# A change to a kernel

A Trainium2 kernel in raw Bass. Each change is traced through the code before it is run; then its result is given, and at the end why.

## The inputs

From the reference program:

~~~python
kernel_name = 'mk_sandwich_d1_jaxref_r4_2e3101'
~~~

The reference program's inputs, by name, type and shape:

~~~text
L0_attn_x: float32 [2, 1024, 1024]
L0_attn_Wq: float32 [1024, 1024]
L0_attn_Wk: float32 [256, 1024]
L0_attn_Wv: float32 [256, 1024]
L0_attn_Wo: float32 [1024, 1024]
L0_ffn_gate_Wq: int32 [2752, 512]
L0_ffn_up_Wq: int32 [2752, 512]
L0_ffn_down_Wq: int32 [1024, 1376]
L0_ffn_gate_scale: float32 [2752, 16]
L0_ffn_gate_zero: float32 [2752, 16]
L0_ffn_up_scale: float32 [2752, 16]
L0_ffn_up_zero: float32 [2752, 16]
L0_ffn_down_scale: float32 [1024, 43]
L0_ffn_down_zero: float32 [1024, 43]
~~~

## The kernel

This version passes the check below. Parts that the changes do not touch are left out, as marked.

~~~python
import numpy as np
import concourse.bass as bass
from concourse import mybir
from contextlib import ExitStack
F32 = mybir.dt.float32
F16 = mybir.dt.float16
BF16 = mybir.dt.bfloat16
I32 = mybir.dt.int32
ACT = mybir.ActivationFunctionType
ALU = mybir.AluOpType
AX = mybir.AxisListType
P = 128
BATCH, T, E = 2, 1024, 1024
TOK = BATCH * T
NT = TOK // P
NC = E // P
HEADS, KVH, DH = 32, 8, 32
GQ = HEADS // KVH
UT = T // P
QW = GQ * P
HALF = DH // 2
GW = 2 * P
NPAIR = HEADS // 8 + 1
TB = 512
NTB = TOK // TB
INTER = 2752
GROUPS, GROUP_I = INTER // 256, 256
LASTW = (INTER - GROUPS * GROUP_I) // 2
EPS = 1e-5
XS = 1024.0
FS = 512.0
QS = 2.0 ** -24
MS = 2.0 ** 15
HS = 2.0 ** -45
SV, SK, SQ, SO, SG, SU, SD = 0, 1, 2, 6, 7, 8, 9
NSCALE = 10
REGION = 7 * UT * NC * P
MASKED = -3.0e38
def wait(eng, sem, value):
    if isinstance(value, int) and value <= 0:
        return
    eng.wait_ge(sem, value)
def apart(eng, sem):
    eng.sem_inc(sem, 1)
def loop(eng, first, last, body):
    body(first)
    if last - first > 1:
# ... lines 48 to 54 stand in the diff
        ps = lambda n, s, d: ctx.enter_context(nc.psum_tensor("a_" + n, s, d))
        sem = lambda n: ctx.enter_context(nc.semaphore("a_" + n))
        whl = [K.weights[:, g, :, :, :] for g in range(N_GROUPS)]
        wraw = sb("wraw", [P, 2, NC * GW], F32)
        xin = sb("xin", [P, 3, E], F32)
        tab = sb("tab", [P, 3, T], F32)
        ra = sb("ra", [P, 2, 2, TB], F32)
        rb = sb("rb", [P, 2, 2, TB], F32)
        rhl = sb("rhl", [P, 2, 2, 2, TB], F16)
        ident32 = sb("ident32", [P, P], F32)
        zs = sb("zs", [P, 2, 344], F32)
# ... lines 66 to 72 stand in the diff
        st6 = sb("st6", [P, 2, 2, 6], F32)
        mv = sb("mv", [P, 2, 2], F32)
        ve = sb("ve", [P, 2], F32)
        sd = sb("sd", [P, 2], F32)
        rs = sb("rs", [P, 2], F32)
        XP = ps("xp", [P, NC, P], F32)
        VP = [ps(f"vp{i}", [P, TB], F32) for i in range(2)]
        PR = [[ps(f"pr{i}{h}", [P, TB], F32) for h in range(2)] for i in range(2)]
        x_in = [sem(f"x_in{i}") for i in range(3)]
        w_in = [sem(f"w_in{i}") for i in range(2)]
        tab_in, z_in = sem("tab_in"), sem("z_in")
# ... lines 84 to 90 stand in the diff
        p_mm, r_mul, r_add, r_hi, r_lo = (sem(n) for n in ("p_mm", "r_mul", "r_add", "r_hi", "r_lo"))
        r_out = [sem("r_out0"), sem("r_out1")]
        xv = x.rearrange("(n p) e -> n p e", p=P)
        block = ctx.enter_context(nc.Block())
        def pairs():
            return [(k, k // NPAIR, k % NPAIR) for k in range(NTB * NPAIR)]
# ... lines 97 to 102 stand in the diff
            else:
                eng.wait_ge(lo_pool, g - 1)
        @block.sync
        def _(sp):
            def load_x(n):
                wait(sp, tr_ok, n - 2)
                sp.dma_start(xin[:, n % 3, :], xv[n]).then_inc(x_in[n % 3], 16)
            def load_w(g):
# ... lines 111 to 117 stand in the diff
                    src = wo[:, (g - N_GROUPS) * NC * GW:(g - N_GROUPS + 1) * NC * GW]
                sp.dma_start(wraw[:, g % 2, :], src).then_inc(w_in[g % 2], 16)
            def load_z(i):
                wait(sp, z_used, i // 2)
                sp.dma_start(zs[:, i % 2, :], szs[i]).then_inc(z_in, 16)
            def store(k, t, j):
                sp.wait_ge(r_lo, k + 1)
                dram = K.k_dram if j == 0 else K.q_dram
                row = 0 if j == 0 else (j - 1) * GW
                for half in range(2):
                    for hl in range(2):
                        dst = dram[hl, row:row + GW, t * TB:(t + 1) * TB]
                        dst = dst.rearrange("(h x d) n -> h x d n", x=2, d=HALF)[:, half, :, :]
                        sp.dma_start(dst, rhl[:, k % 2, half, hl, :]).then_inc(r_out[k % 2], 16)
            load_x(0)
            load_w(0)
# ... lines 134 to 141 stand in the diff
            load_x(5)
            for k, t, j in pairs():
                if k < 2:
                    load_w(k + 4)
                elif k < 6:
                    load_w(k + 4)
                elif k < 12:
                    load_z(k - 6)
                n = next_tile(k)
                if n is not None and n + 2 < NT:
                    load_x(n + 2)
                store(k, t, j)
            for i in range(2):
                sp.wait_ge(r_out[i], 64 * NTB * NPAIR // 2)
        @block.gpsimd
        def _(pool):
            nc.gpsimd.memset(ident32[:], 0.0).then_inc(const_ok, 1)
            nc.gpsimd.memset(K.ident[:], 0.0).then_inc(const_ok, 1)
            nc.gpsimd.memset(K.identb[:], 0.0).then_inc(const_ok, 1)
            nc.gpsimd.memset(K.maskb[:], 0.0).then_inc(const_ok, 1)
            pool.wait_ge(const_ok, 4)
            for m in (ident32, K.ident, K.identb):
                nc.gpsimd.affine_select(out=m[:], in_=m[:], compare_op=ALU.not_equal, fill=1.0, base=0,
# ... lines 165 to 184 stand in the diff
                if k + 3 < N_GROUPS:
                    low(k + 3)
# ... lines 187 to 196 stand in the diff
            def link(ins):
                links[0] += 1
                ins.then_inc(chain, 1)
                dve.wait_ge(chain, links[0])
            def statistics(n):
                i, k = n % 3, n % 2
                dve.wait_ge(x_in[i], (n // 3 + 1) * 16)
                for h in range(2):
                    nc.vector.bn_stats(st6[:, k, h, :], xin[:, i, h * 512:(h + 1) * 512]).then_inc(stats, 1)
                dve.wait_ge(stats, n * 3 + 2)
                nc.vector.bn_aggr(mv[:, k, :], st6[:, k, :, :]).then_inc(stats, 1)
                dve.wait_ge(stats, n * 3 + 3)
                nc.vector.tensor_scalar(ve[:, k:k + 1], mv[:, k, 1:2], EPS, None, ALU.add).then_inc(var_ok, 1)
            def normalise(n):
                i, k = n % 3, n % 2
                dve.wait_ge(std_ok, n + 1)
                nc.vector.reciprocal(rs[:, k:k + 1], sd[:, k:k + 1]).then_inc(rstd_ok, 1)
                dve.wait_ge(rstd_ok, n + 1)
                nc.vector.tensor_scalar(xin[:, i, :], xin[:, i, :], mv[:, k, 0:1], rs[:, k:k + 1],
                                        ALU.subtract, ALU.mult).then_inc(xn_ok, 1)
            def low(n):
                dve.wait_ge(hi_ok, n + 1)
                nc.vector.tensor_tensor(K.xT[:, 1, :, n * P:(n + 1) * P], XP[:], K.xT[:, 0, :, n * P:(n + 1) * P],
                                        ALU.subtract).then_inc(lo_ok, 1)
            def greatest(g):
                dve.wait_ge(w_in[g % 2], (g // 2 + 1) * 16)
# ... lines 223 to 231 stand in the diff
                                        ALU.mult, ALU.add).then_inc(sc_ok, 1)
                link(nc.vector.tensor_scalar(K.inv[:, a:b].bitcast(I32), ebits[:, a:b], float(14 << 23), None,
                                             ALU.subtract))
            def weight_low(g):
                dve.wait_ge(w_hi, g + 1)
                nc.vector.scalar_tensor_tensor(whl[g][:, 1, :, :], wraw[:, g % 2, :].rearrange("p (c n) -> p c n", c=NC),
                                               K.sc[:, g:g + 1], whl[g][:, 0, :, :], ALU.mult, ALU.subtract)\
                    .then_inc(lo_dve, 1)
            def rotate(k, t):
                if k == 0:
                    dve.wait_ge(tab_in, 16)
                dve.wait_ge(p_mm, k + 1)
                wait(dve, r_lo, k - 1)
                t0 = t % 2 * TB
                for out, half, first in ((ra, 0, 1), (rb, 1, 0)):
                    src = PR[k % 2][half][:, None, :].broadcast_to([P, 2, TB])
                    nc.vector.tensor_tensor(out[:, k % 2, :, :], src, tab[:, first:first + 2, t0:t0 + TB], ALU.mult)\
                        .then_inc(r_mul, 1)
            def ffn_bound(m):
                dve.wait_ge(z_in, 32 * (m + 1))
                nc.vector.scalar_tensor_tensor(zab[:], zs[:, 1, :], -1.0, zs[:, 1, :], ALU.mult, ALU.max)\
                    .then_inc(z_step, 1)
                dve.wait_ge(z_step, 2 * m + 1)
                nc.vector.scalar_tensor_tensor(zab[:], zab[:], 15.0, zs[:, 0, :], ALU.add, ALU.mult)\
                    .then_inc(z_step, 1)
                dve.wait_ge(z_step, 2 * m + 2)
                nc.vector.tensor_reduce(own[:, SG + m:SG + m + 1], zab[:], AX.X, ALU.max, apply_absolute_value=True)\
                    .then_inc(rest_max, 1)
                dve.wait_ge(rest_max, m + 1)
                dve.sem_inc(z_used, 1)
# ... lines 262 to 284 stand in the diff
                    statistics(n)
                if k + 3 < N_GROUPS + N_WO:
                    greatest(k + 3)
# ... lines 288 to 303 stand in the diff
            nc.vector.tensor_scalar(tmp1[:, 4:5], K.inv[:, SV:SV + 1], 2.0 ** 14, None, ALU.mult)
            nc.vector.tensor_scalar(tmp1[:, 5:6], K.inv[:, SG:SG + 1], 2.0 ** 17, None, ALU.mult)
            nc.vector.tensor_scalar(tmp2[:, 1:2], K.inv[:, SU:SU + 1], 2.0 ** 18, None, ALU.mult)
            nc.vector.tensor_scalar(K.k_gate[:], K.inv[:, SG:SG + 1], 2.0 / FS, None, ALU.mult)
            nc.vector.tensor_scalar(K.sc_gu[:], K.sc[:, SG:SU + 1], 0.5, None, ALU.mult)
            link(nc.vector.tensor_scalar(K.k_h[:], K.sc[:, SG:SG + 1], HS * 2.0 * XS / FS, None, ALU.mult))
            nc.vector.tensor_scalar(K.k_score[:], tmp1[:, 0:4], tmp2[:, 0:1], None, ALU.mult)
            nc.vector.tensor_tensor(K.k_att[:], tmp1[:, 4:5], K.inv[:, SO:SO + 1], ALU.mult)
            link(nc.vector.tensor_tensor(K.k_y[:], tmp1[:, 5:6], tmp2[:, 1:2], ALU.mult))
            link(nc.vector.tensor_tensor(K.k_y[:], K.k_y[:], K.inv[:, SD:SD + 1], ALU.mult))
        @block.scalar
        def _(act):
            def deviation(n):
                k = n % 2
                act.wait_ge(var_ok, n + 1)
                wait(act, rstd_ok, n - 1)
                nc.scalar.activation(sd[:, k:k + 1], ve[:, k:k + 1], ACT.Sqrt, scale=XS ** -2).then_inc(std_ok, 1)
# ... lines 321 to 326 stand in the diff
                nc.scalar.activation(whl[g][:, 0, :, :], raw, ACT.Copy, scale=K.sc[:, g:g + 1]).then_inc(w_hi, 1)
                if g >= 2:
                    act.wait_ge(w_hi, g + 1)
                    nc.scalar.activation(raw, raw, ACT.Copy, scale=K.sc[:, g:g + 1]).then_inc(w_scaled, 1)
            def values(n):
                act.wait_ge(v_mm, n + 1)
                nc.scalar.activation(K.vals[:, n, :], VP[n % 2][:, 0:GW], ACT.Copy, scale=QS).then_inc(v_out, 1)
            def rotated_high(k):
                act.wait_ge(r_add, k + 1)
# ... lines 336 to 351 stand in the diff
            for k, t, j in pairs():
                n = next_tile(k)
                if n is not None:
                    deviation(n)
                if k + 3 < N_GROUPS:
                    weight_high(k + 3)
                rotated_high(k)
                if n is not None:
                    high(n)
                if j == 4 and t + 1 < NTB:
                    for n in range(4 * t + 4, 4 * t + 8):
# ... lines 363 to 369 stand in the diff
                for c in range(NC):
                    last = nc.tensor.transpose(XP[:, c, :], xin[:, n % 3, c * P:(c + 1) * P], ident32[:])
                last.then_inc(tr_ok, 1)
            def values(n):
                pe.wait_ge(lo_ok, n + 1)
                wait(pe, v_out, n - 1)
                if n == 0:
                    wait_group(pe, 0)
                for c in range(NC):
                    for a, b in ((0, 0), (0, 1), (1, 0)):
                        last = nc.tensor.matmul(VP[n % 2][:, 0:GW], K.xT[:, a, c, n * P:(n + 1) * P], whl[0][:, b, c, :],
                                                start=(c == 0 and a == b), stop=(c == NC - 1 and a == 1))
                last.then_inc(v_mm, 1)
# ... lines 383 to 406 stand in the diff
                if j == 4 and t + 1 < NTB:
                    for n in range(4 * t + 4, 4 * t + 8):
                        values(n)
UNITS, BB, QB = 2 * KVH, 36, 6
HB = QB // 2
NQ = BB // QB
NQUADS = UNITS * NQ
MAX_LEAD = NQ + 2
RING, ST_RING, M_RING = 2 * QB, 3, 3
def base(l):
    return l * (l + 1) // 2
def tile_of(s):
    l = 0
    while base(l + 1) <= s:
        l += 1
    return l
def key_tile(s):
    l = tile_of(s)
    return l if s == base(l) else s - base(l) - 1
def blocks_of(g):
    if not 0 <= g < NQUADS:
        return []
    return [(g * QB + i, g // NQ, g % NQ * QB + i) for i in range(QB)]
def unit_maxed(g):
    u, q = divmod(g + MAX_LEAD, NQ)
    return u if q == NQ - 1 and 0 <= u < UNITS else None
def phase_attention(nc, K, wo):
    with ExitStack() as ctx:
        sb = lambda n, s, d: ctx.enter_context(nc.sbuf_tensor("b_" + n, s, d))
        ps = lambda n, s, d: ctx.enter_context(nc.psum_tensor("b_" + n, s, d))
        sem = lambda n: ctx.enter_context(nc.semaphore("b_" + n))
        qst = sb("qst", [P, 3, GQ, T], F16)
        kst = sb("kst", [P, 3, T], F16)
        ones = sb("ones", [P, DH], F32)
        mpart = sb("mpart", [P, GQ, UT, UT], F32)
        negm = sb("negm", [P, GQ * UT], F32)
        maug = sb("maug", [P, 2, GQ * UT], F16)
        mrow = sb("mrow", [2 * GQ * UT, P], F16)
        den32 = sb("den32", [P, 32], F32)
        rden32 = sb("rden32", [P, 32], F32)
        p32 = K.work[:, 0:RING * QW].rearrange("p (r n) -> p r n", r=RING)
        cu = K.work[:, RING * QW:RING * QW + 2 * T].rearrange("p (b n) -> p b n", b=2)
# ... lines 449 to 453 left out
        const_ok, wo_in = sem("const_ok"), sem("wo_in")
# ... lines 455 to 464 left out
        def context_of(u, half):
            return K.ctxT[:, :, u % 2, half, u // 2, :]
        def by_tile(ap):
            return ap.rearrange("p (n q) -> p n q", q=P)
        def wo_chunk(g):
            u, q = divmod(g, NQ)
            return u - 4 if q == 3 and 4 <= u < 4 + NC else None
# ... lines 472 to 475 left out
        def _(sp):
            def load(u):
                wait(sp, st_done, (u - 2) * BB)
                r, b = u // 2, u % 2
                for row, hl in ((0, 0), (DH, 1), (2 * DH, 0)):
                    src = K.q_dram[hl, r * P:(r + 1) * P, b * T:(b + 1) * T].rearrange("(h d) n -> d h n", h=GQ)
                    sp.dma_start(qst[row:row + DH, u % 3, :, :], src).then_inc(ld_in[u % 3], 16)
# ... lines 483 to 496 left out
            def spread(u):
# ... lines 498 to 501 left out
                for h in range(GQ):
                    src = K.den_dram[u:u + 1, h * T:(h + 1) * T]
                    sp.dma_start(rden[h * DH:(h + 1) * DH, :], src.partition_broadcast(DH)).then_inc(d_in, 16)
# ... lines 505 to 508 left out
            sp.dma_start(K.wo_raw, wo.rearrange("p (c n) -> p c n", c=NC)).then_inc(wo_in, 16)
# ... lines 510 to 519 left out
        def _(pe):
            pe.wait_ge(const_ok, 3)
# ... lines 522 to 543 left out
            def weigh(G, u, s):
# ... lines 545 to 554 left out
                for x, lhs in ((0, v), (1, ones[:])):
# ... lines 556 to 586 left out
        def _(act):
# ... lines 588 to 606 left out
            def high(u):
                act.wait_ge(norm_ok, u + 1)
                nc.scalar.activation(context_of(u, 0), by_tile(cu[:, u % 2, :]), ACT.Copy).then_inc(c_hi, 1)
            for g in range(FIRST, LAST + 5):
# ... lines 611 to 621 left out
                if q == 0 and 0 < u <= UNITS:
                    high(u - 1)
                c = wo_chunk(g)
                if c is not None:
                    act.wait_ge(wo_in, 16)
                    wait(act, wo_lo, c)
                    nc.scalar.activation(K.wohl[:, c, 0, :], K.wo_raw[:, c, :], ACT.Copy, scale=K.sc[:, SO:SO + 1])\
                        .then_inc(wo_hi, 1)
        @block.vector
        def _(dve):
            dve.wait_ge(const_ok, 3)
            def block_max(G, u, s):
# ... lines 634 to 637 left out
                nc.vector.tensor_reduce(mpart[:, :, l, s - base(l)], M[G % M_RING][:].rearrange("p (h c) -> p h c", h=GQ),
                                        AX.X, ALU.max).then_inc(m_red, 1)
            def unit_max(u):
                dve.wait_ge(m_red, (u + 1) * BB)
                nc.vector.tensor_reduce(negm[:], mpart[:].rearrange("p h t k -> p (h t) k"), AX.X, ALU.max,
# ... lines 643 to 645 left out
                nc.vector.tensor_scalar(maug[:, 0, :], negm[:], 1.0 / MS, None, ALU.mult).then_inc(maug_hi, 1)
                dve.wait_ge(maug_hi, u + 1)
                nc.vector.scalar_tensor_tensor(maug[:, 1, :], negm[:], 1.0 / MS, maug[:, 0, :], ALU.mult, ALU.subtract)\
# ... lines 649 to 653 left out
            for g in range(FIRST, LAST + 4):
# ... lines 655 to 666 left out
                if c is not None:
                    dve.wait_ge(wo_hi, c + 1)
                    nc.vector.scalar_tensor_tensor(K.wohl[:, c, 1, :], K.wo_raw[:, c, :], K.sc[:, SO:SO + 1],
                                                   K.wohl[:, c, 0, :], ALU.mult, ALU.subtract).then_inc(wo_lo, 1)
        @block.gpsimd
        def _(pool):
            nc.gpsimd.memset(kst[96:98, :, :], MS).then_inc(const_ok, 1)
            pool.wait_ge(const_ok, 1)
            nc.gpsimd.memset(ones[:], 1.0).then_inc(const_ok, 1)
            nc.gpsimd.memset(mpart[:], MASKED).then_inc(const_ok, 1)
# ... lines 677 to 681 left out
            def normalise(u):
                pool.wait_ge(d_in, (u + 1) * 64)
                pool.wait_ge(cu_ok, (u + 1) * 4)
                nc.gpsimd.tensor_tensor(cu[:, u % 2, :], cu[:, u % 2, :], rden[:], ALU.mult).then_inc(norm_ok, 1)
# ... lines 686 to 689 left out
            for g in range(0, LAST + 5):
# ... lines 691 to 694 left out
                if q == 0 and 0 < u <= UNITS:
                    normalise(u - 1)
# ... lines 697 to 703 left out
ITEMS = (1, 3, 0, 2)
# ... lines 705 to 710 left out
def phase_tail(nc, K, x, x1_dram, gu_q, gu_sz, down_q, down_sz, h_dram, out):
    with ExitStack() as ctx:
        sb = lambda n, s, d: ctx.enter_context(nc.sbuf_tensor("d_" + n, s, d))
        ps = lambda n, s, d: ctx.enter_context(nc.psum_tensor("d_" + n, s, d))
        sem = lambda n: ctx.enter_context(nc.semaphore("d_" + n))
# ... lines 716 to 719 left out
        ident32 = sb("ident32", [P, P], F32)
# ... lines 721 to 727 left out
        const_ok = sem("const_ok")
# ... lines 729 to 740 left out
        def x_of(p, first, last, x):
            return K.X[:, p, first - 1:last - 1, x, :, :].rearrange("p m c q -> p m (c q)")
# ... lines 743 to 746 left out
        weights = lambda ap: ap.rearrange("p (j x c n) -> p j x c n", j=N_PROD, x=2, c=NC // 2)
# ... lines 748 to 753 left out
        packed = lambda ap: ap.bitcast(I32).rearrange("p (j n) -> p j n", j=4)
        scales = lambda ap: ap.bitcast(F32).rearrange("p (j n) -> p j n", j=4)
        halves = lambda ap: ap.bitcast(I32).rearrange("p (r n) -> p r n", r=2)
# ... lines 757 to 761 left out
        gsz_of = lambda c: scales(gap(28, 36) if c == 0 else (gsz0, gsz1)[c % 2])
# ... lines 763 to 772 left out
        dnib = kb(wos, 24, 28).bitcast(I32)
# ... lines 774 to 777 left out
        dq = [ap.bitcast(I32) for ap in (gq0, gq1, rest[:, 0:2 * E], rest[:, 2 * E:4 * E])]
# ... lines 779 to 789 left out
        ZT = [PS[:, 4 + 2 * i:6 + 2 * i, :].rearrange("p h n -> p (h n)").rearrange("p (c q) -> p c q", c=NC) for i in range(2)]
# ... lines 791 to 809 left out
        def _(sp):
# ... lines 811 to 813 left out
            def load_chunk(c):
# ... lines 815 to 817 left out
                if c == 1:
                    sp.wait_ge(y_mm, NT)
                elif c == 2:
# ... lines 821 to 825 left out
                if c == 2:
                    sp.wait_ge(zt_mm, NT)
                for q in range(4):
                    src = gu_sz.rearrange("(j q) n -> q j n", q=4)[q, :, 2 * o:2 * o + 4 * n]
                    sp.dma_start(gsz_of(c)[q * 32:(q + 1) * 32, :, 0:4 * n], src.partition_broadcast(32)).then_inc(z_in[k], 16)
            def load_down(g):
# ... lines 832 to 834 left out
                elif g < D_RING:
# ... lines 836 to 841 left out
                elif g >= D_RING:
                    sp.wait_ge(d_mul, 2 * (g - D_RING + 1))
                for q in range(w // 32):
                    src = down_sz[g * 4 + q:g * 4 + q + 1].rearrange("a x n -> (a x) n")
                    sp.dma_start(dsz[k][q * 32:(q + 1) * 32, :, :], src.partition_broadcast(32)).then_inc(dz_in[k], 16)
            def store(e):
# ... lines 848 to 851 left out
                for half in range(2):
                    n = half * T + b * TB
                    sp.dma_start(h_dram[c, 0:w, :, n:n + TB], hh[e % 2][half][0:w, :, :]).then_inc(h_out[e % 2], 16)
            def load_h(tb, place, signal):
                first, last, space = PLACES[tb % 2][place]
                for a, b, n in ((first, min(last, 2 * GROUPS), P), (max(first, 2 * GROUPS), last, LASTW)):
                    for x in range(2 if a < b else 0):
                        src = h_dram[a:b, 0:n, x, tb * TB:(tb + 1) * TB].rearrange("c p n -> p c n")
                        sp.dma_start(space[0:n, a - first:b - first, x, :], src).then_inc(signal, 16)
# ... lines 861 to 866 left out
            for i in range(NT):
                if i == NT - 1:
# ... lines 869 to 871 left out
                if i + 2 < NT:
                    load(i + 2)
            for c in range(CHUNKS - 1):
                if c + 2 < CHUNKS:
                    load_chunk(c + 2)
                elif c + 2 == CHUNKS:
# ... lines 878 to 908 left out
            for i in range(NT):
# ... lines 910 to 914 left out
                sp.wait_ge(*((o_ok, i + 1) if i < NT - 1 else (o_last, 1)))
                sp.dma_start(outv[i], z[:, i % 2, :]).then_inc(o_out[i % 2], 16)
                if i + 2 < NT:
                    load_res(i + 2)
            for k in range(2):
                sp.wait_ge(o_out[k], 16 * NT // 2)
        @block.tensor
        def _(pe):
            pe.wait_ge(const_ok, 2)
            def transposes(i):
                pe.wait_ge(zn_ok, i + 1)
                wait(pe, zt_out, i - 1)
                for c in range(NC):
                    j0 = c % 4 * 2 * P + c // 4
                    last = nc.tensor.transpose(ZT[i % 2][:, c, :], zn[:, i % 2, j0:j0 + 2 * P - 1:2], ident32[:])
                last.then_inc(zt_mm, 1)
            def product(e, j):
# ... lines 932 to 935 left out
                if e == 0 and j in OPENS:
                    pe.wait_ge(y_out, NT - 1 + BANK[j] // 2)
                elif e == 1 and j == 0:
                    pe.wait_ge(zt_out, NT)
                    pe.wait_ge(x_lo_dve, UT)
                elif e == 1 and j == 3:
# ... lines 942 to 944 left out
                elif j == 1:
                    wait(pe, g2_ok, e - 1)
                    wait(pe, w_ok, 3 * e - 4)
                elif j == 2:
                    wait(pe, t_ok, e - 1)
                elif j == 3:
                    pe.wait_ge(m2_ok, e + 1)
                elif j == 4:
                    pe.wait_ge(u_ok, e + 1)
                elif j == 5:
# ... lines 955 to 957 left out
                for k in range(NC // 2):
                    for a, x in ((0, 0), (0, 1), (1, 0)):
                        last = nc.tensor.matmul(bank(e, j)[0:w, :], wc[c % 2][:, j, a, k, 0:w],
                                                K.X[:, 4 * b:4 * b + 4, FACTOR[j], x, k, :],
                                                start=(j in OPENS and k == 0 and a == x), stop=(k == NC // 2 - 1 and a == 1),
                                                skip_group_check=True)
                last.then_inc(mm, 1)
            def down(i, c):
# ... lines 966 to 973 left out
                elif c == 0:
# ... lines 975 to 978 left out
                elif i % 4 == 0:
# ... lines 980 to 989 left out
            for i in range(NT):
                wait(pe, y_out, i - 1)
                for c in range(NC):
                    for a, b in ((0, 0), (0, 1), (1, 0)):
                        for h in range(2):
                            last = nc.tensor.matmul(Y[i % 2][:, h * 512:(h + 1) * 512], K.ctxT[:, i // 2, i % 2, a, c, :],
                                                    K.wohl[:, c, b, h * 512:(h + 1) * 512],
                                                    start=(c == 0 and a == b), stop=(c == NC - 1 and a == 1))
# ... lines 998 to 1000 left out
            for e in range(N_E):
                for j in range(N_PROD):
                    if e == 0 and j == 4:
                        transposes(NT - 1)
# ... lines 1005 to 1015 left out
            for i in range(4, NT):
                for c in range(CHUNKS):
                    down(i, c)
        def split(c, j):
            w = width(c)
            if j in SUM_OF:
                q = SUM_OF[j]
                src, ready = wsum_of(c)[:, q % 2, 0:4 * w], (w_sum, 5 * c + q + 1)
            else:
                k = 0 if j == 1 else 3
                src, ready = wf_of(c)[:, k, 0:4 * w], (w_mul, 4 * c + ITEMS.index(k) + 1)
            src = src.rearrange("p (j i) -> p j i", j=4)
            return [wc[c % 2][:, j, x, :, 0:w] for x in range(2)], src, ready
        @block.scalar
        def _(act):
            act.wait_ge(const_ok, 3)
            def normalise(i):
                act.wait_ge(var_ok, i + 1)
                wait(act, rs_ok, 2 * i - 1)
                nc.scalar.activation(sd[:, 0:1], ve[:], ACT.Sqrt, bias=EPS).then_inc(std_ok, 1)
                act.wait_ge(nb_ok, i + 1)
                wait(act, x1_out[i % 2], i // 2 * 16)
                nc.scalar.activation(x1[:, i % 2, :], Y[i % 2][:], ACT.Identity, bias=nb[:], scale=rs[:, 0:1])\
                    .then_inc(y_out, 1)
            def deviation(i):
                act.wait_ge(stats, 6 * i + 6)
                wait(act, rs2_ok, i)
                nc.scalar.activation(sd[:, 1:2], mv[:, 1, 1:2], ACT.Sqrt, bias=eps2[:], scale=FS ** -2).then_inc(std2_ok, 1)
# ... lines 1044 to 1052 left out
            def x_high(p, part):
# ... lines 1054 to 1058 left out
                elif part == 0:
# ... lines 1060 to 1063 left out
            def high(c, j):
                (hi, _), src, ready = split(c, j)
                act.wait_ge(*ready)
                wait(act, mm, 2 * N_PROD * (c - 1))
                if c == 1:
                    act.wait_ge(x_lo_dve, UT)
                    act.wait_ge(x_lo_pool, UT)
                nc.scalar.activation(hi, src, ACT.Copy).then_inc(w_hi, 1)
# ... lines 1072 to 1091 left out
            def high1(e):
# ... lines 1093 to 1095 left out
                if e == 1:
                    act.wait_ge(x1_out[0], 16 * NT // 2)
# ... lines 1098 to 1102 left out
            def down_high(c):
# ... lines 1104 to 1106 left out
                nc.scalar.activation(wd[0:n, c, 0, :], dwf[0:n, c % 2, :], ACT.Copy, scale=K.sc[0:n, SD:SD + 1]).then_inc(d_hi, 1)
# ... lines 1108 to 1118 left out
            for i in range(NT):
                normalise(i)
                if i == NT - 1:
                    keep_m2(0)
                deviation(i)
# ... lines 1124 to 1128 left out
                if i in (4, 5):
                    for j in ((0, 1), range(2, N_PROD))[i - 4]:
                        high(0, j)
            keep_m1(0)
            copy_out(NT - 1)
# ... lines 1134 to 1139 left out
            for e in range(1, N_E):
                c, b = divmod(e, 2)
                ahead = (lambda j: high(c + 1, j)) if b and c + 1 < CHUNKS else (lambda j: None)
# ... lines 1143 to 1163 left out
            for i in range(NT):
# ... lines 1165 to 1167 left out
        def _(dve):
            dve.wait_ge(const_ok, 3)
            def statistics(i, j, src):
                n = (2 * i + j) * 3
                for h in range(2):
                    nc.vector.bn_stats(st6[:, j, h, :], src[:, h * 512:(h + 1) * 512]).then_inc(stats, 1)
# ... lines 1174 to 1180 left out
            def x_sums():
                dve.wait_ge(zt_out, NT)
# ... lines 1183 to 1204 left out
            def scaled(c, i):
# ... lines 1206 to 1209 left out
                nc.vector.scalar_tensor_tensor(dst, dst, K.sc_gu[:, k % 2:k % 2 + 1], s, ALU.mult, ALU.mult).then_inc(w_mul, 1)
            def low(c, j):
                (hi, lo), src, _ = split(c, j)
                dve.wait_ge(w_hi, N_PROD * c + j + 1)
                nc.vector.tensor_tensor(lo, src, hi, ALU.subtract).then_inc(w_lo, 1)
# ... lines 1215 to 1229 left out
            def gated1(e):
                n = width(e // 2)
                dve.wait_ge(g1_ok, e + 1)
                nc.vector.scalar_tensor_tensor(g1[0:n, :], g1[0:n, :], K.k_h[0:n, :], bank(e, 3)[0:n, :], ALU.mult, ALU.mult)\
# ... lines 1234 to 1243 left out
            def low2(e):
                n = width(e // 2)
                dve.wait_ge(hi2_ok, e + 1)
                nc.vector.scalar_tensor_tensor(hh[e % 2][1][0:n, 1, :], t[0:n, :], K.k_h[0:n, :], hh[e % 2][1][0:n, 0, :],
                                               ALU.mult, ALU.subtract).then_inc(lo2_ok, 1)
# ... lines 1249 to 1267 left out
            def down_scaled(c):
                n = width(c)
                dve.wait_ge(d_sub, c + 1)
                nc.vector.tensor_tensor(dwf[0:n, c % 2, :], dwf[0:n, c % 2, :], dsz[c // 2 % D_RING][0:n, 0, :], ALU.mult)\
                    .then_inc(d_mul, 1)
            def down_low(c):
                n = width(c)
                dve.wait_ge(d_hi, c + 1)
                nc.vector.scalar_tensor_tensor(wd[0:n, c, 1, :], dwf[0:n, c % 2, :], K.sc[0:n, SD:SD + 1], wd[0:n, c, 0, :],
                                               ALU.mult, ALU.subtract).then_inc(d_lo, 1)
            def norm(i):
# ... lines 1279 to 1285 left out
                nc.vector.tensor_scalar(o_ve[:, k:k + 1], o_mv[:, k, 1:2], K.k_y[:], K.k_y[:], ALU.mult, ALU.mult).then_inc(o_var, 1)
# ... lines 1287 to 1290 left out
                nc.vector.tensor_scalar(o_rs[:, k:k + 1], o_rs[:, k:k + 1], K.k_y[:], None, ALU.mult).then_inc(o_rs_ok, 1)
                dve.wait_ge(o_rs_ok, 2 * i + 2)
                nc.vector.scalar_tensor_tensor(o_nb[:, k:k + 1], o_mv[:, k, 0:1], -1.0, o_rs[:, k:k + 1], ALU.mult, ALU.mult)\
                    .then_inc(o_nb_ok, 1)
            for i in range(NT):
# ... lines 1296 to 1298 left out
                nc.vector.tensor_scalar(ve[:], mv[:, 0, 1:2], K.k_att[:], K.k_att[:], ALU.mult, ALU.mult)\
# ... lines 1300 to 1304 left out
                nc.vector.tensor_scalar(rs[:, 0:1], rs[:, 0:1], K.k_att[:], None, ALU.mult).then_inc(rs_ok, 1)
                dve.wait_ge(rs_ok, 2 * i + 2)
                nc.vector.scalar_tensor_tensor(nb[:], mv[:, 0, 0:1], -1.0, rs[:, 0:1], ALU.mult, ALU.mult)\
# ... lines 1308 to 1319 left out
                nc.vector.tensor_scalar(zn[:, k, :], x1[:, k, :], mv[:, 1, 0:1], rs[:, 1:2], ALU.subtract, ALU.mult)\
# ... lines 1321 to 1327 left out
                elif i == 3:
# ... lines 1329 to 1333 left out
                elif i == 4:
# ... lines 1335 to 1338 left out
                elif i == 5:
# ... lines 1340 to 1363 left out
            for e in range(1, N_E):
# ... lines 1365 to 1371 left out
                elif second:
                    low(c + 1, 0)
                    low(c + 1, 1)
                elif b == 0:
# ... lines 1376 to 1386 left out
                elif second:
                    low(c + 1, 2)
                    low(c + 1, 3)
                elif b == 0:
# ... lines 1391 to 1399 left out
                elif second:
                    low(c + 1, 4)
                elif b == 0:
# ... lines 1403 to 1412 left out
                elif second:
                    low(c + 1, 5)
                elif b == 0:
# ... lines 1416 to 1434 left out
            for i in range(NT):
                norm(i)
                if i == NT - 1:
                    dve.wait_ge(z_ok, NT)
# ... lines 1439 to 1441 left out
        def _(pool):
            nc.gpsimd.memset(ident32[:], 0.0).then_inc(const_ok, 1)
            pool.wait_ge(const_ok, 1)
            nc.gpsimd.affine_select(out=ident32[:], in_=ident32[:], compare_op=ALU.not_equal, fill=1.0, base=0,
                                    pattern=[[-1, P]], channel_multiplier=1).then_inc(const_ok, 1)
            nc.gpsimd.memset(eps2[:], EPS / FS ** 2).then_inc(const_ok, 1)
            def combine(c, q):
# ... lines 1449 to 1451 left out
                if c == 1 and q == 0:
                    pool.wait_ge(x1_out[1], 16 * NT // 2)
                    pool.wait_ge(zn_ok, NT)
# ... lines 1455 to 1462 left out
            def gated2(e):
# ... lines 1464 to 1466 left out
                nc.gpsimd.tensor_tensor(t[0:n, :], t[0:n, :], g2[0:n, :], ALU.mult).then_inc(h2_ok, 1)
# ... lines 1468 to 1498 left out
            for i in range(NT - 1):
# ... lines 1500 to 1505 left out
def build(nc, x, wqkv, wo, szs, gu_q, gu_sz, down_q, down_sz, tables, q_dram, k_dram, den_dram, x1_dram, h_dram, out):
    K = Shared()
    K.q_dram, K.k_dram, K.den_dram = q_dram, k_dram, den_dram
    with ExitStack() as ctx:
        sb = lambda n, s, d: ctx.enter_context(nc.sbuf_tensor(n, s, d))
# ... lines 1511 to 1518 left out
        K.xT = region[:, 0:2 * NC * TOK].rearrange("p (x c n) -> p x c n", x=2, c=NC)
        K.weights = region[:, 2 * NC * TOK:].rearrange("p (g x c n) -> p g x c n", g=N_GROUPS, x=2, c=NC)
        K.work = region[:, 0:REGION - 2 * NC * TOK].bitcast(F32)
        K.ctxT = region[:, REGION - 2 * NC * TOK:].rearrange("p (n b x c q) -> p n b x c q", n=UT, b=BATCH, x=2, c=NC)
        K.X = region[:].rearrange("p (n m x c q) -> p n m x c q", n=UT, m=7, x=2, c=NC // 2)
        K.region = region
        with nc.sbuf_tensor("held", [P, N_SUM * TB], F32) as held:
            K.vals = held[:, 0:NT * GW].rearrange("p (n c) -> p n c", n=NT)
            K.maskb = held[:, NT * GW:NT * GW + QW // 2].bitcast(BF16)
            K.sums = held[:].rearrange("p (s n) -> p s n", s=N_SUM)
            phase_project(nc, K, x, wqkv, wo, szs, tables)
            with nc.sbuf_tensor("wos", [P, NC + 1, 2 * E], F16) as wos:
                K.wohl = wos[:, 0:NC, :].rearrange("p c (x n) -> p c x n", x=2)
                K.wo_raw = wos[:, 1:NC + 1, :].bitcast(F32)
# ... lines 1533 to 1556 left out
def kernel(**inputs):
# ... lines 1558 to 1562 left out
    wqkv = w.reshape(6, GW, NC, P).transpose(0, 3, 2, 1).reshape(6, P, NC * GW)
    wo = a["attn_Wo"].T.reshape(NC, P, E).transpose(1, 0, 2).reshape(P, NC * E)
# ... lines 1565 to 1591 left out
~~~

## The check

Each version is built for the chip and then run in the instruction-level simulator with its race detector on. The run must end, and the outputs must be finite and agree with the reference within bounds. A version can fail by a data race, a semaphore race, a deadlock, NaN or inf, wrong values, a read of memory that it has not written, or a refusal by the build. The simulator fills memory that was never written with NaN and refuses most reads of bytes that still belong to an earlier tile.

## Change 1, to the kernel above

~~~diff
--- before.py
+++ after.py
@@ -48,7 +48,7 @@
         with eng.Fori(first + 1, last) as r:
             body(r)
     body(last)
-N_GROUPS, N_WO = 6, 4
+N_GROUPS, N_WO, N_BOUND = 6, 4, 3
 def phase_project(nc, K, x, wqkv, wo, szs, tables):
     with ExitStack() as ctx:
         sb = lambda n, s, d: ctx.enter_context(nc.sbuf_tensor("a_" + n, s, d))
@@ -66,7 +66,9 @@
         zab = sb("zab", [P, 344], F32)
         wpart = sb("wpart", [P, N_WO], F32)
         own = sb("own", [P, 16], F32)
-        allm = sb("allm", [P, 16], F32)
+        ones = sb("ones", [P, P], F32)
+        top = sb("top", [P, 16], F32)
+        spread4 = sb("spread4", [P, 4], F32)
         ebits = sb("ebits", [P, 16], I32)
         tmp1 = sb("tmp1", [P, 8], F32)
         tmp2 = sb("tmp2", [P, 3], F32)
@@ -84,7 +86,8 @@
         const_ok = sem("const_ok")
         stats, var_ok, std_ok, rstd_ok, xn_ok = (sem(n) for n in ("stats", "var_ok", "std_ok", "rstd_ok", "xn_ok"))
         tr_ok, hi_ok, lo_ok = sem("tr_ok"), sem("hi_ok"), sem("lo_ok")
-        w_max, w_all, chain, sc_ok = sem("w_max"), sem("w_all"), sem("chain"), sem("sc_ok")
+        w_bound, w_max, w_row, w_top, w_all = (sem(n) for n in ("w_bound", "w_max", "w_row", "w_top", "w_all"))
+        chain, sc_ok = sem("chain"), sem("sc_ok")
         w_hi, w_scaled, lo_dve, lo_pool = sem("w_hi"), sem("w_scaled"), sem("lo_dve"), sem("lo_pool")
         z_step, z_used, rest_max = sem("z_step"), sem("z_used"), sem("rest_max")
         v_mm, v_out = sem("v_mm"), sem("v_out")
@@ -97,6 +100,8 @@
         def next_tile(k):
             t, j = divmod(k, NPAIR)
             return 4 * (t + 1) + j if t + 1 < NTB and j < 4 else None
+        def gathered(g):
+            return PR[1][1] if g < N_BOUND else VP[0]
         def wait_group(eng, g):
             if g < 2:
                 eng.wait_ge(lo_dve, g + 1)
@@ -111,7 +116,7 @@
                 if 2 <= g < N_GROUPS + 2:
                     wait_group(sp, g - 2)
                 elif g >= N_GROUPS + 2:
-                    sp.wait_ge(w_max, g - 1)
+                    sp.wait_ge(w_max, g - 1 - N_BOUND)
                 if g < N_GROUPS:
                     src = wqkv[g]
                 else:
@@ -134,8 +139,8 @@
             load_x(1)
             load_w(1)
             load_x(2)
+            load_x(3)
             sp.dma_start(tab[:], tables).then_inc(tab_in, 16)
-            load_x(3)
             load_w(2)
             load_x(4)
             load_w(3)
@@ -165,20 +170,13 @@
                                         pattern=[[-1, P]], channel_multiplier=1).then_inc(const_ok, 1)
             nc.gpsimd.affine_select(out=K.maskb[:], in_=K.maskb[:], compare_op=ALU.is_ge, fill=MASKED, base=0,
                                     pattern=[[0, GQ], [-1, P]], channel_multiplier=1).then_inc(const_ok, 1)
-            def all_max(g):
-                pool.wait_ge(w_max, g + 1)
-                nc.gpsimd.partition_all_reduce(allm[:, g:g + 1], own[:, g:g + 1], P, bass.bass_isa.ReduceOp.max)\
-                    .then_inc(w_all, 1)
+            nc.gpsimd.memset(ones[:], 1.0).then_inc(const_ok, 1)
             def low(g):
                 pool.wait_ge(w_scaled, g - 1)
                 nc.gpsimd.tensor_tensor(whl[g][:, 1, :, :], wraw[:, g % 2, :].rearrange("p (c n) -> p c n", c=NC),
                                         whl[g][:, 0, :, :], ALU.subtract).then_inc(lo_pool, 1)
-            for g in range(3):
-                all_max(g)
             low(2)
             for k, t, j in pairs():
-                if k + 3 < N_GROUPS:
-                    all_max(k + 3)
                 pool.wait_ge(r_mul, 2 * k + 2)
                 nc.gpsimd.tensor_tensor(ra[:, k % 2, :, :], ra[:, k % 2, :, :], rb[:, k % 2, :, :], ALU.add)\
                     .then_inc(r_add, 1)
@@ -187,10 +185,6 @@
                 pool.wait_ge(r_hi, k + 1)
                 nc.gpsimd.tensor_tensor(rhl[:, k % 2, :, 1, :], ra[:, k % 2, :, :], rhl[:, k % 2, :, 0, :],
                                         ALU.subtract).then_inc(r_lo, 1)
-                if k == 15:
-                    pool.wait_ge(rest_max, 4)
-                    nc.gpsimd.partition_all_reduce(allm[:, SO:SD + 1], own[:, SO:SD + 1], P,
-                                                   bass.bass_isa.ReduceOp.max).then_inc(w_all, 1)
         @block.vector
         def _(dve):
             links = [0]
@@ -223,9 +217,17 @@
                 out = own[:, g:g + 1] if g < N_GROUPS else wpart[:, g - N_GROUPS:g - N_GROUPS + 1]
                 nc.vector.tensor_reduce(out, wraw[:, g % 2, :], AX.X, ALU.max, apply_absolute_value=True)\
                     .then_inc(w_max, 1)
-            def scales(a, b, n_all):
-                dve.wait_ge(w_all, n_all)
-                link(nc.vector.tensor_scalar(ebits[:, a:b], allm[:, a:b].bitcast(I32), 0x7F800000, None,
+            def highest(g):
+                dve.wait_ge(w_row, g + 1)
+                if g < N_GROUPS:
+                    nc.vector.tensor_reduce(top[0:1, g:g + 1], gathered(g)[0:1, 0:P], AX.X, ALU.max).then_inc(w_top, 1)
+                else:
+                    link(nc.vector.tensor_reduce(top[0:4, g:g + 1], gathered(g)[0:4, 0:P], AX.X, ALU.max))
+                    nc.vector.tensor_scalar(spread4[0:4, :], ident32[0:4, 0:4], top[0:4, g:g + 1], None, ALU.mult)\
+                        .then_inc(w_top, 1)
+            def scales(a, b, g):
+                dve.wait_ge(w_all, g + 1)
+                link(nc.vector.tensor_scalar(ebits[:, a:b], gathered(g)[:, P:P + b - a].bitcast(I32), 0x7F800000, None,
                                              ALU.bitwise_and))
                 link(nc.vector.tensor_scalar(ebits[:, a:b], ebits[:, a:b], float(27 << 23), None, ALU.max))
                 nc.vector.tensor_scalar(K.sc[:, a:b].bitcast(I32), ebits[:, a:b], -1.0, float(268 << 23),
@@ -262,23 +264,23 @@
             statistics(0)
             normalise(0)
             statistics(1)
-            greatest(0)
+            highest(0)
+            normalise(1)
+            scales(0, 1, 0)
             low(0)
-            normalise(1)
-            scales(0, 1, 1)
             statistics(2)
+            weight_low(0)
             low(1)
-            greatest(1)
             normalise(2)
-            weight_low(0)
-            scales(1, 2, 2)
+            highest(1)
+            scales(1, 2, 1)
             statistics(3)
             low(2)
             normalise(3)
             weight_low(1)
-            greatest(2)
             low(3)
-            scales(2, 3, 3)
+            highest(2)
+            scales(2, 3, 2)
             for k, t, j in pairs():
                 n = next_tile(k)
                 if n is not None:
@@ -288,16 +290,19 @@
                 if n is not None:
                     normalise(n)
                 if k + 3 < N_GROUPS:
-                    scales(k + 3, k + 4, k + 4)
+                    highest(k + 3)
+                    scales(k + 3, k + 4, k + 3)
                 rotate(k, t)
                 if n is not None:
                     low(n)
                 if k in (9, 11, 13):
                     ffn_bound((k - 9) // 2)
                 if k == 14:
-                    dve.wait_ge(w_max, N_GROUPS + N_WO)
+                    dve.wait_ge(w_max, N_GROUPS + N_WO - N_BOUND)
                     nc.vector.tensor_reduce(own[:, SO:SO + 1], wpart[:], AX.X, ALU.max).then_inc(rest_max, 1)
-            scales(SO, SD + 1, N_GROUPS + 1)
+                if k == 16:
+                    highest(N_GROUPS)
+            scales(SO, SD + 1, N_GROUPS)
             root = float(np.sqrt(np.float32(DH)))
             nc.vector.tensor_scalar(tmp1[:, 0:4], K.inv[:, SQ:SQ + 4], 2.0 ** 14 / root, None, ALU.mult)
             nc.vector.tensor_scalar(tmp2[:, 0:1], K.inv[:, SK:SK + 1], 2.0 ** 14, None, ALU.mult)
@@ -321,6 +326,12 @@
             def high(n):
                 act.wait_ge(tr_ok, n + 1)
                 nc.scalar.activation(K.xT[:, 0, :, n * P:(n + 1) * P], XP[:], ACT.Copy).then_inc(hi_ok, 1)
+            def bound(g):
+                act.wait_ge(w_in[g % 2], (g // 2 + 1) * 16)
+                if g:
+                    act.wait_ge(w_bound, g)
+                nc.scalar.activation(whl[5].rearrange("p x c n -> p (x c n)")[:, 0:NC * GW].bitcast(BF16),
+                                     wraw[:, g % 2, :], ACT.Abs, accum_out=own[:, g:g + 1]).then_inc(w_bound, 1)
             def weight_high(g):
                 act.wait_ge(sc_ok, g + 1)
                 raw = wraw[:, g % 2, :].rearrange("p (c n) -> p c n", c=NC)
@@ -336,16 +347,19 @@
                 wait(act, r_out[k % 2], 64 * (k // 2))
                 nc.scalar.activation(rhl[:, k % 2, :, 0, :], ra[:, k % 2, :, :], ACT.Copy).then_inc(r_hi, 1)
             deviation(0)
+            bound(0)
             deviation(1)
             high(0)
             weight_high(0)
             deviation(2)
             high(1)
+            bound(1)
+            high(2)
+            deviation(3)
             weight_high(1)
-            deviation(3)
-            high(2)
             values(0)
             high(3)
+            bound(2)
             weight_high(2)
             for n in range(1, 4):
                 values(n)
@@ -363,7 +377,27 @@
                         values(n)
         @block.tensor
         def _(pe):
-            pe.wait_ge(const_ok, 8)
+            pe.wait_ge(const_ok, 9)
+            def gather(g):
+                if g < N_BOUND:
+                    pe.wait_ge(w_bound, g + 1)
+                elif g < N_GROUPS:
+                    pe.wait_ge(w_max, g + 1 - N_BOUND)
+                else:
+                    pe.wait_ge(rest_max, 4)
+                wait(pe, sc_ok, g)
+                if g >= N_BOUND:
+                    pe.wait_ge(v_out, 4 if g < N_GROUPS else NT)
+                src = own[:, g:g + 1] if g < N_GROUPS else own[:, SO:SD + 1]
+                nc.tensor.transpose(gathered(g)[0:1 if g < N_GROUPS else 4, 0:P], src, ident32[:]).then_inc(w_row, 1)
+            def broadcast(g):
+                pe.wait_ge(w_top, g + 1)
+                if g < N_GROUPS:
+                    nc.tensor.matmul(gathered(g)[:, P:P + 1], ones[0:1, :], top[0:1, g:g + 1], start=True, stop=True)\
+                        .then_inc(w_all, 1)
+                else:
+                    nc.tensor.matmul(gathered(g)[:, P:P + 4], ones[0:4, :], spread4[0:4, :], start=True, stop=True)\
+                        .then_inc(w_all, 1)
             def transposes(n):
                 pe.wait_ge(xn_ok, n + 1)
                 wait(pe, lo_ok, n)
@@ -383,24 +417,41 @@
             def project(k, t, j):
                 if t == 0:
                     wait_group(pe, j + 1)
+                if k == 1:
+                    pe.wait_ge(sc_ok, N_BOUND)
                 pe.wait_ge(lo_ok, 4 * t + 4)
                 wait(pe, r_mul, 2 * k - 2)
                 for half in range(2):
                     for c in range(NC):
+                        if half == 1 and c == NC // 2 and k + 3 < N_GROUPS:
+                            gather(k + 3)
                         for a, b in ((0, 0), (0, 1), (1, 0)):
                             last = nc.tensor.matmul(PR[k % 2][half][:], whl[j + 1][:, a, c, half * P:(half + 1) * P],
                                                     K.xT[:, b, c, t * TB:(t + 1) * TB],
                                                     start=(c == 0 and a == b), stop=(c == NC - 1 and a == 1))
                 last.then_inc(p_mm, 1)
             transposes(0)
+            gather(0)
+            broadcast(0)
             transposes(1)
+            values(0)
             transposes(2)
-            values(0)
+            gather(1)
+            broadcast(1)
+            values(1)
             transposes(3)
-            for n in range(1, 4):
+            for n in range(2, 4):
                 values(n)
+            gather(2)
+            broadcast(2)
             for k, t, j in pairs():
                 project(k, t, j)
+                if k + 3 < N_GROUPS:
+                    broadcast(k + 3)
+                if k == 15:
+                    gather(N_GROUPS)
+                if k == 16:
+                    broadcast(N_GROUPS)
                 n = next_tile(k)
                 if n is not None:
                     transposes(n)
~~~

### Trace

1. The hunks in order.
   - `N_BOUND = 3` is added.
   - `allm` is removed; `ones`, `top` and `spread4` are added.
   - Semaphores `w_bound`, `w_row` and `w_top` are added.
   - `gathered(g)` names PSUM `PR[1][1]` for g below 3 and `VP[0]` after.
   - SP: the wait in `load_w` for g >= 8 becomes `w_max >= g - 4`; `load_x(3)` moves ahead of the `tab` load.
   - Pool: `all_max` and the final all-reduce go; a memset of `ones` comes.
   - DVE: `highest(g)` is new, `scales` reads PSUM, `greatest(0..2)` go, and the prologue is reordered.
   - ACT: `bound(g)` writes `own[:, g]` and scratch in `whl[5]`; the prologue is reordered.
   - PE: `const_ok` becomes 9, `gather` and `broadcast` are new, `project` gets a `sc_ok` wait and a gather in its middle, and the prologue is reordered.

2. Counts of `w_max`. `greatest(3)` at k = 0 gives 1. The load of g = 8 overwrites slot 0, last held by group 6, whose `greatest(6)` gives count 4; the wait is 8 - 1 - 3 = 4. The load of g = 9 waits for 5, which is group 7. At k = 14 the wait is 6 + 4 - 3 = 7, the number of groups 3 to 9. These agree.

3. `const_ok`. The old PE wait was 8 (four memsets, four selects), and the memset of `ones` makes 9. `ones` is therefore written before any PE read. `top[0:1, g]` is written by `highest(g)` and read after `w_top >= g + 1`.

4. `bound(g)`. The scratch is 8 * 256 = 2048 two-byte elements of `whl[5]`, the first half of its 4096. Successive bounds are separated by `act.wait_ge(w_bound, g)`. The real write of `whl[5]` is `weight_high(5)`, behind `sc_ok >= 6`, which lies after `w_bound` 3 through gather and scales. No overlap remains. The accumulator output adds results along the free dimension, as the Trainium skill's page "ScalarE activation tables: per-element evaluation and per-set limits" states, so `own` holds a sum of magnitudes. That is an upper bound of the maximum, perhaps 2^8 to 2^10 too large. The scale remains a power of two and `K.inv` follows it. Fp16 halves of V, K and Q lose some low bits, and the stored context most of all. Whether the bounds notice is not settled by printed lines, but no overflow can come from a smaller scale.

5. PSUM use. `gather(g)` waits for `sc_ok >= g`, so the earlier reading of the bank by `scales(g - 1)` is over, since `link` puts that read before the `sc_ok` increment. `project(1)` writes `PR[1][1]` only after `sc_ok >= 3`. For `VP[0]`, `scales(5, 6, 5)` is the last early reader. `project(4)` waits in `wait_group(pe, 5)` for `lo_pool >= 4`, which needs `w_scaled`, then `sc_ok >= 6`, before `values(4)` writes the bank. The broadcast with `start=True` clears bits and not the row already transposed, and nothing accumulates there. Operand shapes are [128,1] with a 128-square identity to [1,128], and [1,128] with [1,1] to [128,1]; both fit a bank.

6. Can the new prologue run to its end now that PE feeds the scales? First trips:
   - PE `transposes(0)` waits for `xn_ok` 1. `gather(0)` waits for `w_bound` 1, met by ACT `bound(0)` after `deviation(0)`.
   - DVE `highest(0)` gives `w_top` 1 and `broadcast(0)` gives `w_all` 1. `normalise(1)` needs `std_ok` 2 from `deviation(1)`, which precedes `high(0)` on ACT, so it is met. `scales(0, 1, 0)` gives `sc_ok` 1.
   - ACT `weight_high(0)` passes. PE `transposes(1)` needs `lo_ok` 1, met by `low(0)`. DVE `weight_low(0)` gives `lo_dve` 1, and PE `values(0)` gives `v_mm` 1.

7. Middle part. ACT `deviation(2)` and `high(1)` pass with `var_ok` 3 and `tr_ok` 2. `low(1)` gives `lo_ok` 2, `normalise(2)` gives `xn_ok` 3, and PE `transposes(2)` passes. `bound(1)` gives `w_bound` 2, then `gather(1)`, `highest(1)`, `broadcast(1)` and `scales(1, 2, 1)` bring `sc_ok` to 2. PE `values(1)` needs `lo_ok` 2 and skips its `v_out` wait, because n - 1 = 0. ACT runs `high(2)`, `deviation(3)` and `weight_high(1)`. DVE runs `statistics(3)`, `low(2)`, `normalise(3)` and `weight_low(1)`. PE `transposes(3)` passes with `xn_ok` 4 and `lo_ok` 3.

8. The third group. ACT issues `values(0)` (`v_out` = 1), `high(3)`, then `bound(2)` (`w_bound` = 3; its data was requested after `lo_dve` 1). Next is `weight_high(2)`, whose first line is `act.wait_ge(sc_ok, g + 1)`, that is `sc_ok >= 3`. Only after it come `for n in range(1, 4): values(n)`, the sole source of `v_out` 2.

9. PE at that time runs `for n in range(2, 4): values(n)` and only then `gather(2)` and `broadcast(2)`. `values(2)` has `wait(pe, v_out, n - 1)`, value 1, met. `values(3)` has the same line with value 2. `v_out` stands at 1, and the increment to 2 is ACT `values(1)`, behind `weight_high(2)`.

10. Does anything else supply `sc_ok` 3? It is incremented only in `scales`. DVE after `low(3)` sits in `highest(2)`, at `dve.wait_ge(w_row, 3)`. `w_row` 3 comes from `gather(2)` on PE, behind `values(3)`. The Pool reduction that formerly gave `w_all` without PE is deleted, and no other `w_all` increment exists beside `broadcast`.

11. The cycle: PE `values(3)` needs `v_out` 2. ACT `values(1)` lies behind `weight_high(2)`, which needs `sc_ok` 3. DVE `scales(2, 3, 2)` needs `w_row` 3 and `w_all` 3, which come from PE `gather(2)` and `broadcast(2)`, issued after `values(3)`. Each queue's waits hold its later instructions, so timing cannot open it. Pool stands at `w_scaled >= 1` in `low(2)`, itself behind `weight_high(2)`, and gives nothing.

12. Remaining places. The last gather, at k = 15, waits for `v_out` 16 and `rest_max` 4 (three `ffn_bound` plus k = 14), which would be consistent. The SBUF tensors' own sizes grow by 528 bytes per partition; the total cannot be formed from printed lines.

13. Weighing. The looser scale in step 4 is a possible accuracy matter that would show only in a finished run. The cycle of step 11 is certain on every schedule and occurs in the prologue of the first phase, before any output. The forecast is a hang with PE, ACT, DVE and Pool all waiting.

Verdict before the run: it deadlocks (chance of passing: 3 in 100).

### Result

The version deadlocked.

~~~text
DeadlockException: Deadlock detected!
simulate(): machine quiescent with 62 timeline(s) still parked — deadlock:
  core 0 I-1068: parked on SemWait { wait: SyncWait { sync_type: semaphore, id: 131, ant_name: Some("a_v_out"), wait_mode: sem_ge_imm, wait_value: Some(2), wait_reg: None }, receive_overhead_ns: 29 }
  core 0 I-1085: parked on DeviceAc
~~~

## Trying a fix

Step 11 found it: the message's `a_v_out` with `wait_value: Some(2)` is PE `values(3)`; the second entry is cut. With the ACT order kept, `gather(2)` and `broadcast(2)` must precede that call. Moving only this pair after `values(2)` leaves the new scale path and the ACT order intact.

~~~diff
--- before.py
+++ after.py
@@ -441,8 +441,8 @@
             values(1)
             transposes(3)
-            for n in range(2, 4):
-                values(n)
+            values(2)
             gather(2)
             broadcast(2)
+            values(3)
             for k, t, j in pairs():
                 project(k, t, j)
~~~

`values(2)` needs only `v_out` 1, and `bound(2)` then supplies `gather(2)`. The scale releases `weight_high(2)`, after which ACT `values(1)` frees PE `values(3)`. The two calls use `VP` and `PR[1][1]` separately, and no count changes. Later gathers find their counts in order. The remaining risk is accuracy from the summed magnitudes, or a race or space fault in left-out lines; the fp16 high and low halves likely absorb the looser scale. Chance of passing: 82 in 100.

The patched version passed the check.

The run confirms that issuing `gather(2)` and `broadcast(2)` before PE `values(3)` opens the ring, and that the looser scales stay within the check's bounds; the patched version was not run on a chip. The patch cures the fault and keeps the Pool reduction removed. It gives up the adjacency of `values(2)` and `values(3)` on PE. By the code, issuing ACT `values(1)` before `weight_high(2)` would also do (not run).

## Why change 1 failed

The rule comes from the code: each queue meets its waits in program order, so a wait is safe only if its source does not lie behind something that the same queue issues later. Before the change ACT also issued `weight_high(2)` before `values(1)`, but the maximum of group 2 came from the Pool's `all_max`, which waited only for `w_max` and here needed nothing that PE issues from `values(3)` on.

On a chip the semaphores would wait for ever too (not run); the Trainium skill's page on debugging hangs lists an unsatisfiable set of semaphore waits as a cause.

The trace in hindsight. The forecast of a hang was right, by the true cause. Steps 8 to 11 decided it. Recounted: `const_ok` 9, `w_max` waits 4, 5 and 7, `rest_max` 4, growth of the tensors' own sizes 528 bytes. Step 4 left accuracy open, and its factor "2^8 to 2^10" was a guess; the patched run, which keeps `bound`, answers the question of accuracy for the check. It also settles the doubt of step 12 about space, and shows that the last gather at k = 15 runs through.

To carry over. When work moves into another engine's queue, here a reduction from Pool to PE, list for each new instruction what waits on its result, directly or through other queues. Then check that no earlier instruction of that queue needs something queued behind such a waiter, here a PSUM evacuation on ACT behind `weight_high(2)`.
